# A change to a kernel

A Trainium2 kernel in raw Bass. Each change is traced through the code before it is run; then its result is given, and at the end why.

## The inputs

From the reference program:

~~~python
kernel_name = 'mk_seq_postln_d1_jaxref_r8_3d1109'
~~~

The reference program's inputs, by name, type and shape:

~~~text
L0_attn_x: float32 [4, 256, 256]
L0_attn_w_in: float32 [1280, 256]
L0_attn_w_out: float32 [256, 256]
L0_ffn_gate_w: float32 [64, 256]
L0_ffn_experts_w1: float32 [64, 176, 256]
L0_ffn_experts_w2: float32 [64, 256, 176]
L0_ffn_shared_gate_up: float32 [704, 256]
L0_ffn_shared_down: float32 [256, 352]
~~~

## The kernel

This version passes the check below. Parts that the changes do not touch are left out, as marked.

~~~python
from contextlib import ExitStack
import concourse.bass as bass
from concourse import mybir
P = 128
F32 = mybir.dt.float32
BF16 = mybir.dt.bfloat16
U32 = mybir.dt.uint32
I32 = mybir.dt.int32
ALU = mybir.AluOpType
ACT = mybir.ActivationFunctionType
AX_X = mybir.AxisListType.X
B, S, D = 4, 256, 256
T = B * S
TT = T // P
TB = S // P
DC = D // P
HEADS, HD, CHUNK = 16, 16, 64
E, I, K = 64, 176, 6
IH = I // 2
SI = 2 * I
SM = [128, 128, 96]
RMS_EPS, LN_EPS = 1.1920928955078125e-07, 1e-5
RMAX = T // P
NTILE = RMAX * E
MT = E
XW = D + E
U = 8
LAG = 6
MAGIC = 12582912.0
C_ID, C_TRI, C_ONE, C_IOTA, C_TOK = 0, 128, 256, 384, 448
C_HS, C_JM, C_TWO, C_EPS, C_RMS, C_PAD = 456, 488, 489, 490, 491, 492
C_HX = C_PAD + P
C_END = C_HX + 2 * P
QA, QK, QV, QQ, QG = 3, 1, 2, 0, 4
def build(nc, x_tok, x_t, w_in, w_out, gate, w1, w2, gu, down, const, out):
    x1_dram = nc.dram_tensor("x1_rows", [T + P, XW], F32).ap()
    table_dram = nc.dram_tensor("slot_tokens", [NTILE, P], F32).ap()
    sum_dram = [nc.dram_tensor(f"sum{i}", [T + P, D], F32).ap() for i in range(2)]
    with ExitStack() as ctx:
        def sb(name, shape, dt=F32):
            return ctx.enter_context(nc.sbuf_tensor(name, shape, dt))
        def sem(name):
            return ctx.enter_context(nc.semaphore(name))
        bank = [ctx.enter_context(nc.psum_tensor(f"bank{i}", [P, 512], F32)) for i in range(8)]
        cst = sb("cst", [P, C_END])
# ... lines 46 to 50 left out
        guw = sb("guw", [P, DC, 2 * SI])
        downw = sb("downw", [P, 3, D])
        tri = sb("tri", [P, P], BF16)
        ones = sb("ones", [P, P], BF16)
        half = sb("half", [P, S])
        zero = sb("zero", [P, NTILE])
        W = DC * S
        shared_mem = sb("shared_mem", [P, max(18 * W, U * (3 * D + I))])
        (av0, av1, kk0, kk1, vv0, vv1, qq0, qq1, gg0, gg1, sq, first, carry, pref, rp, wk, st, yT) = [
            shared_mem[:, i * W:(i + 1) * W] for i in range(18)]
        av, kk, vv, qq, gg = (av0, av1), (kk0, kk1), (vv0, vv1), (qq0, qq1), (gg0, gg1)
# ... lines 62 to 65 left out
        mv = sb("mv", [P, TB, 2])
        ve = sb("ve", [P, TB])
        rstd = sb("rstd", [P, TB])
        x1 = sb("x1", [P, TT, D])
        x1T = sb("x1T", [P, DC, T])
# ... lines 71 to 93 left out
        tidf = sb("tidf", [MT, 1])
# ... lines 95 to 97 left out
        over_slots = sb("over_slots", [MT, P])
        gidx = sb("gidx", [P, E], U32)
        over_gidx = sb("over_gidx", [P, MT], U32)
        gcur = sb("gcur", [P, U], U32)
        sg = [sb(f"sg{i}", [P, 512]) for i in range(2)]
        hsh = sb("hsh", [P, 3, T])
        w1r = sb("w1r", [P, U, DC * I])
# ... lines 105 to 110 left out
        loaded = [sem(f"loaded{i}") for i in range(9)]
        LX, LXT, LWIN, LWOUT, LGATE, LGU, LDN, LCST, LDN2 = range(9)
        proj_ready = sem("proj_ready")
        evac = sem("evac")
# ... lines 115 to 118 left out
        qscale_used = sem("qscale_used")
        y_ready = sem("y_ready")
        attn_ready = sem("attn_ready")
        attn_used = sem("attn_used")
        var_ready = sem("var_ready")
        rstd_ready = sem("rstd_ready")
        x1_ready = sem("x1_ready")
        x1_stored = sem("x1_stored")
        x1t_ready = sem("x1t_ready")
        x1t_copied = sem("x1t_copied")
# ... lines 129 to 133 left out
        scattered = sem("scattered")
        zero_ready = sem("zero_ready")
        table_zeroed = sem("table_zeroed")
        half_ready = sem("half_ready")
        tri_ready = sem("tri_ready")
        exp_ready = sem("exp_ready")
        sh_gu_ready = sem("sh_gu_ready")
        sh_silu_ready = sem("sh_silu_ready")
        sh_h_ready = sem("sh_h_ready")
        sh_y_ready = sem("sh_y_ready")
        sh_y_used = sem("sh_y_used")
        cnt_ready = sem("cnt_ready")
        tid_ready = sem("tid_ready")
        trow_ready = sem("trow_ready")
# ... lines 148 to 151 left out
        gcur_ready = sem("gcur_ready")
        pool_turn = sem("pool_turn")
# ... lines 154 to 160 left out
        added = [sem(f"added{u}") for u in range(U)]
# ... lines 162 to 185 left out
        y_copied = sem("y_copied")
# ... lines 187 to 191 left out
        def wait_from(eng, s, base, off):
            if isinstance(base, int) and base + off <= 0:
                return
            eng.wait_ge(s, base + off)
        block = ctx.enter_context(nc.Block())
        @block.sync
        def _(sp):
            sp.dma_start(xT[:], x_t.rearrange("(c p) t -> p c t", p=P)).then_inc(loaded[LXT], 16)
            sp.dma_start(win[:], w_in.rearrange("(c p) n -> p c n", p=P)).then_inc(loaded[LWIN], 16)
            sp.dma_start(cst[:], const).then_inc(loaded[LCST], 16)
            sp.dma_start(wout[:], w_out.rearrange("(c p) n -> p c n", p=P)).then_inc(loaded[LWOUT], 16)
            sp.dma_start(xtok[:], x_tok.rearrange("(t p) d -> p t d", p=P)).then_inc(loaded[LX], 16)
            sp.dma_start(gatew[:], gate.rearrange("(c p) n -> p c n", p=P)).then_inc(loaded[LGATE], 16)
            sp.wait_ge(loaded[LCST], 16)
            sp.dma_start(table_dram.rearrange("(n p) c -> p n c", p=P),
                         cst[:, None, C_PAD:C_PAD + P].broadcast_to([P, NTILE // P, P])).then_inc(table_zeroed, 16)
            sp.wait_ge(zero_ready, 1)
            sp.dma_start(x1_dram[T:T + P, :], zero[:, 0:XW]).then_inc(pads_stored, 16)
            sp.dma_start(sum_dram[0][T:T + P, :], zero[:, 0:D]).then_inc(pads_stored, 16)
            sp.dma_start(sum_dram[1].rearrange("(n p) d -> p n d", p=P),
                         zero[:, None, 0:D].broadcast_to([P, TT + 1, D])).then_inc(pads_stored, 16)
            sp.dma_start(guw[:], gu.rearrange("(c p) n -> p c n", p=P)).then_inc(loaded[LGU], 16)
            sp.dma_start(downw[:, 0:2, :], down[0:2 * P].rearrange("(c p) n -> p c n", p=P)).then_inc(loaded[LDN], 16)
            sp.dma_start(downw[0:SM[2], 2, :], down[2 * P:SI]).then_inc(loaded[LDN2], 16)
            def load_weights(u, expert):
                sp.dma_start(w1r[:, u, :], w1[bass.ds(expert * P, P), :]).then_inc(w_ready[u], 16)
                sp.dma_start(w2r[:, u, :], w2[bass.ds(expert * IH, IH), :]).then_inc(w_ready[u], 16)
            for j in range(U):
                load_weights(j, j)
            for b in range(B):
                sp.wait_ge(x1_ready, b + 1)
                sp.dma_start(x1_dram[b * S:(b + 1) * S, 0:D].rearrange("(t p) d -> p t d", p=P),
                             x1[:, b * TB:(b + 1) * TB, :]).then_inc(x1_stored, 16)
            sp.wait_ge(cw_ready, 1)
            sp.dma_start(x1_dram[0:T, D:XW].rearrange("(t p) e -> p t e", p=P), cw[:]).then_inc(cw_stored, 16)
            sp.wait_ge(scattered, 16 * TT * K)
            sp.dma_start(slots[:], table_dram[0:E, :]).then_inc(slots_loaded, 16)
            sp.wait_ge(sh_y_used, TT)
            sp.dma_start(sum_dram[0][0:T].rearrange("(t p) d -> p t d", p=P), x1[:]).then_inc(base_stored, 16)
            with sp.Fori(0, E // U - 1) as g:
                for u in range(U):
                    sp.wait_ge(ymm_ready, U * g + u + 1)
                    sp.wait_ge(w_ready[u], 32 * g + 32)
                    load_weights(u, U * g + U + u)
            over = sp.value_load(meta[0:1, MT:MT + 1], min_val=0, max_val=MT)
            with sp.If(over > 0):
                sp.wait_ge(ymm_ready, E)
                with sp.Fori(0, over) as n:
                    tile = sp.value_load(meta[0:1, bass.ds(n, 1)], min_val=E, max_val=NTILE - 1)
                    expert = sp.snap(tile % E)
                    sp.dma_start(w1r[:, 0, :], w1[bass.ds(expert * P, P), :]).then_inc(over_w, 16)
                    sp.dma_start(w2r[:, 0, :], w2[bass.ds(expert * IH, IH), :]).then_inc(over_w, 16)
                    sp.wait_ge(over_added, 16 * n + 16)
                    sp.sem_inc(sp_turn, 1)
            sp.wait_ge(routed_done, 1)
            for b in range(B):
                for dst, src in ((x1, sum_dram[0]), (xtok, sum_dram[1])):
                    sp.dma_start(dst[:, b * TB:(b + 1) * TB, :],
                                 src[b * S:(b + 1) * S].rearrange("(t p) d -> p t d", p=P)).then_inc(sum_loaded[b], 16)
            for t in range(TT):
                sp.wait_ge(fin_ready, t + 1)
                sp.dma_start(out[t * P:(t + 1) * P, :], x1[:, t, :]).then_inc(out_stored, 16)
            sp.wait_ge(out_stored, 16 * TT)
        @block.gpsimd
        def _(pool):
            nc.gpsimd.memset(zero[:], 0.0).then_inc(zero_ready, 1)
            nc.gpsimd.memset(half[:], -0.5).then_inc(half_ready, 1)
            pool.wait_ge(half_ready, 1)
            for t in range(B + 3):
                if 0 <= t - 1 < B:
                    pool.wait_ge(var_ready, t)
                    if t > 1:
                        pool.wait_ge(x1_ready, t - 1)
                    nc.gpsimd.tensor_tensor(rstd[:], ve[:], half[:, 0:TB], ALU.pow).then_inc(rstd_ready, 1)
                if 0 <= t - 3 < B:
                    b = t - 3
                    pool.wait_ge(slot_ready, b + 1)
                    if b == 0:
                        pool.wait_ge(table_zeroed, 16)
                        pool.wait_ge(loaded[LCST], 16)
                    for n in range(b * TB * K, (b + 1) * TB * K):
                        t_ = n // K
                        nc.gpsimd.indirect_dma_start(
                            table_dram.rearrange("a b -> (a b)").rearrange("(n o) -> n o", o=1),
                            bass.IndirectOffsetOnAxis(ap=slot[:, n:n + 1], axis=0),
                            cst[:, C_TOK + t_:C_TOK + t_ + 1], None).then_inc(scattered, 16)
            pool.wait_ge(gidx_ready, 1)
            pool.wait_ge(x1_stored, 16 * B)
            pool.wait_ge(cw_stored, 16)
            pool.wait_ge(pads_stored, 48)
            def gather(g, off):
                u = off % U
                if off >= U:
                    pool.wait_ge(added[u], 16 * (g + off // U))
                    pool.sem_inc(pool_turn, 1)
                nc.gpsimd.tensor_copy(gcur[:, u:u + 1], gidx[:, bass.ds(U * g + off, 1)]).then_inc(gcur_ready, 1)
                pool.wait_ge(gcur_ready, U * g + off + 1)
                pool.sem_inc(pool_turn, 1)
                nc.gpsimd.indirect_dma_start(xg[:, u, :], None, x1_dram,
                                             bass.IndirectOffsetOnAxis(ap=gcur[:, u:u + 1], axis=0)
                                             ).then_inc(xg_ready[u], 16)
            def add(g, off):
                u, before = off % U, off - 2
                if before >= 0:
                    pool.wait_ge(added[before % U], 16 * (g + before // U + 1))
                pool.wait_ge(y_copied, U * g + off + 1)
                pool.sem_inc(pool_turn, 1)
                nc.gpsimd.indirect_dma_start(sum_dram[u % 2], bass.IndirectOffsetOnAxis(ap=gcur[:, u:u + 1], axis=0),
                                             ysb[:, u, :], None, compute_op=ALU.add).then_inc(added[u], 16)
            for s in range(2 * U):
                gather(0, s)
                if s == LAG:
                    pool.wait_ge(base_stored, 16)
                if s >= LAG:
                    add(0, s - LAG)
            with pool.Fori(0, E // U - 2) as g:
                for s in range(2 * U, 3 * U):
                    gather(g, s)
                    add(g, s - LAG)
            for s in range(E, E + LAG):
                add(0, s - LAG)
            for u in range(U):
                pool.wait_ge(added[u], 16 * (E // U))
            pool.wait_ge(meta_ready, 2)
            over = pool.value_load(meta[0:1, MT:MT + 1], min_val=0, max_val=MT)
            with pool.If(over > 0):
                nc.gpsimd.indirect_dma_start(over_slots[:], None, table_dram,
                                             bass.IndirectOffsetOnAxis(ap=tidu[:, 0:1], axis=0)).then_inc(over_rows, 16)
                pool.wait_ge(over_gidx_ready, 1)
                with pool.Fori(0, over) as n:
                    nc.gpsimd.tensor_copy(gcur[:, 0:1], over_gidx[:, bass.ds(n, 1)]).then_inc(over_gcur, 1)
                    pool.wait_ge(over_gcur, n + 1)
                    pool.sem_inc(pool_turn, 1)
# ... lines 325 to 328 left out
                    nc.gpsimd.indirect_dma_start(sum_dram[0], bass.IndirectOffsetOnAxis(ap=gcur[:, 0:1], axis=0),
                                                 ysb[:, 0, :], None, compute_op=ALU.add).then_inc(over_added, 16)
                    pool.wait_ge(over_added, 16 * n + 16)
                    pool.sem_inc(pool_turn, 1)
            pool.sem_inc(routed_done, 1)
        @block.scalar
        def _(act):
            act.wait_ge(loaded[LCST], 16)
            for t in range(B + 2):
                if t < B:
                    i = t % 2
                    if t >= 2:
                        act.wait_ge(y_ready, t - 1)
                    act.wait_ge(proj_ready, 5 * t + 1)
                    nc.scalar.activation(av[i][:], bank[QA][:], ACT.Sigmoid, bias=cst[:, C_TWO:C_TWO + 1]).then_inc(evac, 1)
                    act.wait_ge(proj_ready, 5 * t + 2)
                    nc.scalar.activation(kk[i][:], bank[QK][:], ACT.Tanh).then_inc(evac, 1)
                    act.wait_ge(proj_ready, 5 * t + 3)
                    nc.scalar.activation(vv[i][:], bank[QV][:], ACT.Copy).then_inc(evac, 1)
                    act.wait_ge(proj_ready, 5 * t + 4)
                    if t > 0:
# ... lines 350 to 353 left out
                    nc.scalar.activation(gg[i][:], bank[QG][:], ACT.Sigmoid).then_inc(evac, 1)
                    act.wait_ge(sumsq_ready, t + 1)
                    if t > 0:
                        act.wait_ge(rsq_ready, t)
                    nc.scalar.activation(msq[:], bank[6][0:HEADS, 0:S], ACT.Sqrt,
                                         bias=cst[0:HEADS, C_RMS:C_RMS + 1]).then_inc(msq_ready, 1)
                if 0 <= t - 2 < B:
                    b = t - 2
                    act.wait_ge(x1t_ready, b + 1)
                    nc.scalar.activation(x1T[:, :, b * S:(b + 1) * S],
                                         bank[7][:].rearrange("p (c t) -> p c t", c=DC), ACT.Copy).then_inc(x1t_copied, 1)
            act.wait_ge(mask_ready, B)
            nc.scalar.activation(ex[:], lg[:], ACT.Exp).then_inc(exp_ready, 1)
            for n in range(6):
                m = SM[n // 2]
                act.wait_ge(sh_gu_ready, 2 * n + 1)
                if n >= 2:
                    act.wait_ge(sh_h_ready, n - 1)
                nc.scalar.activation(sg[n % 2][0:m, :], bank[n % 2][0:m, :], ACT.Silu).then_inc(sh_silu_ready, 1)
            def silu(g, off):
                u = off % U
                act.wait_ge(h_ready, U * g + off + 1)
                wait_from(act, ht_ready, U * g, off - (U - 1))
                nc.scalar.activation(hs[:, u, :], bank[2 + u % 2][:, 0:I], ACT.Silu).then_inc(silu_ready, 1)
            def weigh_y(g, off):
                u = off % U
                act.wait_ge(ymm_ready, U * g + off + 1)
                nc.scalar.activation(ysb[:, u, :], bank[6 + u % 2][:, 0:D], ACT.Copy,
                                     scale=xg[:, u, bass.ds(U * g + D + off, 1)]).then_inc(y_copied, 1)
            for s in range(2 * U):
                if s >= 1:
# ... lines 385 to 405 left out
            for t in range(TT):
                act.wait_ge(fvar_ready, t + 1)
                nc.scalar.activation(fstd[:, t:t + 1], fvar[:, t:t + 1], ACT.Sqrt,
                                     bias=cst[:, C_EPS:C_EPS + 1]).then_inc(fstd_ready, 1)
        @block.tensor
        def _(pe):
            mm, tp = nc.tensor.matmul, nc.tensor.transpose
            pe.wait_ge(loaded[LXT], 16)
            pe.wait_ge(loaded[LWIN], 16)
            for t in range(B + 3):
                if 0 <= t - 3 < B:
                    b = t - 3
                    pe.wait_ge(mask_ready, b + 1)
# ... lines 419 to 481 left out
                        last = mm(bank[6][:, c * S:(c + 1) * S], cst[0:HEADS, C_HX + c * P:C_HX + (c + 1) * P],
                                  rsq[:], start=True, stop=True)
                    last.then_inc(qscale_ready, 1)
            pe.wait_ge(rank_used, B)
            for k in range(TT):
                last = mm(bank[5][:, 0:E], ones[:], mask[:, k, :], start=(k == 0), stop=(k == TT - 1))
            last.then_inc(cnt_ready, 1)
            pe.wait_ge(loaded[LGU], 16)
            pe.wait_ge(evac, 6 * B)
            for n in range(6):
                m, half_ = SM[n // 2], n % 2
                if n >= 2:
                    pe.wait_ge(sh_h_ready, n - 1)
                for part, bk in ((0, n % 2), (1, 2 + n % 2)):
                    col = part * SI + (n // 2) * P
                    for c in range(DC):
                        last = mm(bank[bk][0:m, :], guw[:, c, col:col + m], x1T[:, c, half_ * 512:(half_ + 1) * 512],
                                  start=(c == 0), stop=(c == DC - 1))
                    last.then_inc(sh_gu_ready, 1)
                if n == 0:
                    pe.wait_ge(tid_ready, 2)
                    mm(bank[7][0:1, 0:MT], tidf[:, 0:1], cst[0:MT, C_ID:C_ID + MT],
                       start=True, stop=True).then_inc(trow_ready, 1)
            pe.wait_ge(loaded[LDN], 16)
            pe.wait_ge(loaded[LDN2], 16)
            pe.wait_ge(sh_h_ready, 6)
            pe.wait_ge(qscale_used, B)
            for t in range(TT):
                bk = 4 if t % 2 == 0 else 6
                if t >= 2:
                    pe.wait_ge(sh_y_used, t - 1)
                for n, m in enumerate(SM):
                    last = mm(bank[bk][:, 0:D], hsh[0:m, n, t * P:(t + 1) * P], downw[0:m, n, :],
                              start=(n == 0), stop=(n == 2))
                last.then_inc(sh_y_ready, 1)
            pe.wait_ge(slots_loaded, 16)
            pe.wait_ge(meta_ready, 2)
            tp(bank[7][:, 0:E], slots[:], cst[0:E, C_ID:C_ID + E]).then_inc(slots_turned, 1)
            pe.wait_ge(sh_y_used, TT)
            pe.wait_ge(gidx_ready, 1)
            def turn_x(g, off):
                u = off % U
                pe.wait_ge(xg_ready[u], 16 * (g + off // U + 1))
                wait_from(pe, xt_copied, U * g, off - 1)
                for c in range(DC):
                    last = tp(bank[u % 2][:, c * P:(c + 1) * P], xg[:, u, c * P:(c + 1) * P], ident)
                last.then_inc(xt_ready, 1)
            def up(g, off):
                u = off % U
                pe.wait_ge(w_ready[u], 32 * (g + off // U + 1))
                wait_from(pe, silu_ready, U * g, off - 1)
                pe.wait_ge(xt_copied, U * g + off + 1)
                for c in range(DC):
                    last = mm(bank[2 + u % 2][:, 0:I], xgT[:, u, c * P:(c + 1) * P],
                              w1r[:, u, c * I:(c + 1) * I], start=(c == 0), stop=(c == DC - 1))
                last.then_inc(h_ready, 1)
            def turn_h(g, off):
                u = off % U
                wait_from(pe, ht_copied, U * g, off - 1)
                pe.wait_ge(silu_ready, U * g + off + 1)
                for c in range(2):
                    last = tp(bank[4 + u % 2][0:IH, c * P:(c + 1) * P], hs[:, u, c * IH:(c + 1) * IH], ident)
                last.then_inc(ht_ready, 1)
            def down_(g, off):
                u = off % U
                wait_from(pe, y_copied, U * g, off - 1)
                pe.wait_ge(ht_copied, U * g + off + 1)
                for c in range(2):
                    last = mm(bank[6 + u % 2][:, 0:D], hT[0:IH, u, c * P:(c + 1) * P],
                              w2r[:, u, c * D:(c + 1) * D], start=(c == 0), stop=(c == 1))
                last.then_inc(ymm_ready, 1)
# ... lines 553 to 598 left out
        def _(dve):
            v = nc.vector
            steps = [0]
            def link(ins):
                steps[0] += 1
                ins.then_inc(dstep, 1)
                dve.wait_ge(dstep, steps[0])
# ... lines 606 to 608 left out
            link(v.memset(carry.rearrange(grid, c=DC, s=CHUNK)[:, :, 0, 0:1], 0.0))
            dve.wait_ge(loaded[LCST], 16)
            v.tensor_copy(tri[:], cst[:, C_TRI:C_TRI + P]).then_inc(tri_ready, 1)
            v.tensor_copy(ones[:], cst[:, C_ONE:C_ONE + P]).then_inc(tri_ready, 1)
            def recurrence(b):
                i = b % 2
                a, k_, v_, q_, g_ = av[i], kk[i], vv[i], qq[i], gg[i]
                starts = a[:].rearrange("p (n s) -> p n s", s=CHUNK)[:, :, 0]
                dve.wait_ge(evac, 6 * b + 1)
                link(v.tensor_scalar(a[:], a[:], 0.6, 0.9995, ALU.max, ALU.min))
                link(v.tensor_copy(first.rearrange("p (n s) -> p n s", s=CHUNK)[:, :, 0], starts))
                link(v.memset(starts, 0.0))
                link(v.tensor_tensor_scan(pref, a[:], first, 0.0, ALU.mult, ALU.add))
                link(v.tensor_scalar(rp, pref, 1e-6, None, ALU.max))
                link(v.reciprocal(rp, rp))
                dve.wait_ge(evac, 6 * b + 3)
                link(v.tensor_tensor(wk, k_[:], v_[:], ALU.mult))
                link(v.tensor_tensor(wk, wk, rp, ALU.mult))
                link(v.tensor_copy(carry.rearrange(grid, c=DC, s=CHUNK)[:, :, 1:, 0],
                                   pref.rearrange(grid, c=DC, s=CHUNK)[:, :, 0:S // CHUNK - 1, CHUNK - 1]))
                link(v.tensor_tensor_scan(st, carry, wk, 0.0, ALU.mult, ALU.add))
                dve.wait_ge(msq_ready, b + 1)
                if b > 0:
                    dve.wait_ge(qscale_ready, b)
                v.reciprocal(rsq[:], msq[:]).then_inc(rsq_ready, 1)
                link(v.tensor_tensor(st, pref, st, ALU.mult))
                dve.wait_ge(evac, 6 * b + 5)
                dve.wait_ge(qscale_ready, b + 1)
                v.tensor_tensor(wk, q_[:], bank[6][:], ALU.mult).then_inc(qscale_used, 1)
                dve.wait_ge(qscale_used, b + 1)
                link(v.tensor_tensor(wk, wk, st, ALU.mult))
                link(v.tensor_tensor(wk, wk, v_[:], ALU.subtract))
                dve.wait_ge(evac, 6 * b + 6)
                link(v.tensor_tensor(wk, wk, g_[:], ALU.mult))
                if b > 0:
                    dve.wait_ge(attn_ready, b)
                v.tensor_tensor(yT, wk, v_[:], ALU.add).then_inc(y_ready, 1)
            def norm(b):
                dve.wait_ge(attn_ready, b + 1)
                dve.wait_ge(loaded[LX], 16)
                link(v.tensor_tensor(res[:], bank[7][:].rearrange("p (t d) -> p t d", t=TB),
                                     xtok[:, b * TB:(b + 1) * TB, :], ALU.add))
                for i in range(TB):
                    link(v.bn_stats(bst[:, i, :], res[:, i, :]))
                for i in range(TB):
                    link(v.bn_aggr(mv[:, i, :], bst[:, i, :]))
                v.tensor_scalar(ve[:], mv[:, :, 1], LN_EPS, None, ALU.add).then_inc(var_ready, 1)
                dve.wait_ge(rstd_ready, b + 1)
                for i in range(TB):
                    ins = v.tensor_scalar(x1[:, b * TB + i, :], res[:, i, :], mv[:, i, 0:1], rstd[:, i:i + 1],
                                          ALU.subtract, ALU.mult)
                    if i < TB - 1:
                        link(ins)
                ins.then_inc(x1_ready, 1)
            def choose(b):
                dve.wait_ge(logit_ready, b + 1)
                t0, t1 = b * TB, (b + 1) * TB
                link(v.tensor_copy(lg[:, t0:t1, :], bank[5][:, 0:TB * E].rearrange("p (t e) -> p t e", t=TB)))
                for t in range(t0, t1):
                    link(v.max(top[:, t, :], lg[:, t, :]))
                for t in range(t0, t1):
                    link(v.max_index(topi[:, t, :], top[:, t, :], lg[:, t, :]))
                link(v.tensor_copy(topf[:, t0:t1, :], topi[:, t0:t1, :]))
                for i, t in enumerate(range(t0, t1)):
                    link(v.tensor_tensor(oneh[:, i * K:(i + 1) * K, :],
                                         cst[:, None, C_IOTA:C_IOTA + E].broadcast_to([P, K, E]),
                                         topf[:, t, 0:K, None].broadcast_to([P, K, E]), ALU.is_equal))
                for i, t in enumerate(range(t0, t1)):
                    link(v.tensor_scalar(lg[:, t, :], lg[:, t, :], top[:, t, 0:1], None, ALU.subtract))
                for t in range(t0, t1):
                    i = t - t0
                    with nc.allow_low_precision(reason="zeros and ones are exact in bfloat16"):
                        ins = v.tensor_reduce(mask[:, t, :], oneh[:, i * K:(i + 1) * K, :].rearrange("p k e -> p e k"),
                                              AX_X, ALU.add)
                    if t < t1 - 1:
                        link(ins)
                ins.then_inc(mask_ready, 1)
            def place(b):
                t0, t1 = b * TB, (b + 1) * TB
                dve.wait_ge(rank_ready, b + 1)
                for i in range(TB):
                    ins = v.tensor_tensor(prod[:, i * K:(i + 1) * K, :], oneh[:, i * K:(i + 1) * K, :],
                                          bank[5][:, None, 128 + i * E:128 + (i + 1) * E].broadcast_to([P, K, E]),
                                          ALU.mult)
                    if i < TB - 1:
                        link(ins)
                ins.then_inc(rank_used, 1)
                dve.wait_ge(rank_used, b + 1)
                link(v.tensor_reduce(rsel[:], prod[:], AX_X, ALU.add))
                link(v.tensor_scalar(rfl[:], rsel[:], 1.0 / P, -63.5 / P, ALU.mult, ALU.add))
                link(v.tensor_scalar(rfl[:], rfl[:], MAGIC, -MAGIC, ALU.add, ALU.add))
                link(v.scalar_tensor_tensor(sbase[:], rfl[:], float((E - 1) * P), rsel[:], ALU.mult, ALU.add))
                v.scalar_tensor_tensor(slot[:, t0 * K:t1 * K].rearrange("p (t k) -> p t k", k=K),
                                       topf[:, t0:t1, 0:K], float(P),
                                       sbase[:].rearrange("p (t k) -> p t k", k=K),
                                       ALU.mult, ALU.add).then_inc(slot_ready, 1)
            for t in range(B + 3):
                if 0 <= t - 3 < B:
                    place(t - 3)
                if t < B:
                    recurrence(t)
                if 0 <= t - 1 < B:
                    norm(t - 1)
                if 0 <= t - 2 < B:
                    choose(t - 2)
            dve.wait_ge(exp_ready, 1)
            dve.wait_ge(mask_ready, B)
            link(v.tensor_reduce(den[:], ex[:], AX_X, ALU.add))
            link(v.reciprocal(rden[:], den[:]))
# ... lines 718 to 720 left out
            link(v.reciprocal(rden[:], den[:]))
            v.tensor_tensor(cw[:], ex[:], rden[:, :, None].broadcast_to([P, TT, E]), ALU.mult).then_inc(cw_ready, 1)
            dve.wait_ge(cnt_ready, 1)
            link(v.tensor_copy(cnt[:], bank[5][:, 0:E]))
            for r in range(1, RMAX):
                link(v.tensor_scalar(over[:, r - 1, :], cnt[:], float(P * r), None, ALU.is_gt))
            NO = (RMAX - 1) * E
# ... lines 728 to 730 left out
            link(v.tensor_reduce(osum[:], olt[:], AX_X, ALU.add))
            v.tensor_scalar(tidf[:], osum[0:MT, :], float(E), float(NTILE - 1), ALU.add, ALU.min).then_inc(tid_ready, 1)
            dve.wait_ge(tid_ready, 1)
            v.tensor_copy(tidu[:], tidf[:]).then_inc(tid_ready, 1)
            v.tensor_copy(meta[0:1, MT:MT + 1], opre[0:1, NO - 1:NO]).then_inc(meta_ready, 1)
            dve.wait_ge(trow_ready, 1)
            v.tensor_copy(meta[0:1, 0:MT], bank[7][0:1, 0:MT]).then_inc(meta_ready, 1)
            for n in range(6):
                m, half_ = SM[n // 2], n % 2
                dve.wait_ge(sh_gu_ready, 2 * n + 2)
                dve.wait_ge(sh_silu_ready, n + 1)
                v.tensor_tensor(hsh[0:m, n // 2, half_ * 512:(half_ + 1) * 512], sg[n % 2][0:m, :],
                                bank[2 + n % 2][0:m, :], ALU.mult).then_inc(sh_h_ready, 1)
            for t in range(TT):
                bk = 4 if t % 2 == 0 else 6
                dve.wait_ge(sh_y_ready, t + 1)
                dve.wait_ge(x1_stored, 16 * B)
                v.tensor_tensor(x1[:, t, :], x1[:, t, :], bank[bk][:, 0:D], ALU.add).then_inc(sh_y_used, 1)
            dve.wait_ge(slots_turned, 1)
            v.tensor_copy(gidx[:], bank[7][:, 0:E]).then_inc(gidx_ready, 1)
            def keep_x(g, off):
                u = off % U
                wait_from(dve, h_ready, U * g, off - (U - 1))
                dve.wait_ge(xt_ready, U * g + off + 1)
                v.tensor_copy(xgT[:, u, :], bank[u % 2][:, 0:D]).then_inc(xt_copied, 1)
            def keep_h(g, off):
                u = off % U
                wait_from(dve, ymm_ready, U * g, off - (U - 1))
                dve.wait_ge(ht_ready, U * g + off + 1)
                v.tensor_copy(hT[0:IH, u, :], bank[4 + u % 2][0:IH, 0:2 * P]).then_inc(ht_copied, 1)
# ... lines 761 to 780 left out
            def finish(t):
                dve.wait_ge(fstd_ready, t + 1)
                link(v.reciprocal(fstd[:, t:t + 1], fstd[:, t:t + 1]))
                v.tensor_scalar(x1[:, t, :], x1[:, t, :], fmv[:, t, 0:1], fstd[:, t:t + 1],
                                ALU.subtract, ALU.mult).then_inc(fin_ready, 1)
# ... lines 786 to 814 left out
def kernel(**inputs):
# ... lines 816 to 835 left out
    aps = [nc.dram_tensor(k, a.shape, F32, kind="ExternalInput").ap() for k, a in arrays.items()]
    out = nc.dram_tensor("out", [T, D], F32, kind="ExternalOutput").ap()
# ... lines 838 to 841 left out
~~~

## The check

Each version is built for the chip and then run in the instruction-level simulator with its race detector on. The run must end, and the outputs must be finite and agree with the reference within bounds. A version can fail by a data race, a semaphore race, a deadlock, NaN or inf, wrong values, a read of memory that it has not written, or a refusal by the build. The simulator fills memory that was never written with NaN and refuses most reads of bytes that still belong to an earlier tile.

## Change 1, to the kernel above

~~~diff
--- before.py
+++ after.py
@@ -52,7 +52,6 @@
         downw = sb("downw", [P, 3, D])
         tri = sb("tri", [P, P], BF16)
         ones = sb("ones", [P, P], BF16)
-        half = sb("half", [P, S])
         zero = sb("zero", [P, NTILE])
         W = DC * S
         shared_mem = sb("shared_mem", [P, max(18 * W, U * (3 * D + I))])
@@ -98,7 +97,7 @@
         over_slots = sb("over_slots", [MT, P])
         gidx = sb("gidx", [P, E], U32)
         over_gidx = sb("over_gidx", [P, MT], U32)
-        gcur = sb("gcur", [P, U], U32)
+        gcur = sb("gcur", [P, 2 * U], U32)
         sg = [sb(f"sg{i}", [P, 512]) for i in range(2)]
         hsh = sb("hsh", [P, 3, T])
         w1r = sb("w1r", [P, U, DC * I])
@@ -134,7 +133,10 @@
         scattered = sem("scattered")
         zero_ready = sem("zero_ready")
         table_zeroed = sem("table_zeroed")
-        half_ready = sem("half_ready")
+        kv_ready = sem("kv_ready")
+        gated_q_ready = sem("gated_q_ready")
+        gated_v_ready = sem("gated_v_ready")
+        rest_ready = sem("rest_ready")
         tri_ready = sem("tri_ready")
         exp_ready = sem("exp_ready")
         sh_gu_ready = sem("sh_gu_ready")
@@ -255,14 +257,18 @@
         @block.gpsimd
         def _(pool):
             nc.gpsimd.memset(zero[:], 0.0).then_inc(zero_ready, 1)
-            nc.gpsimd.memset(half[:], -0.5).then_inc(half_ready, 1)
-            pool.wait_ge(half_ready, 1)
             for t in range(B + 3):
-                if 0 <= t - 1 < B:
-                    pool.wait_ge(var_ready, t)
-                    if t > 1:
-                        pool.wait_ge(x1_ready, t - 1)
-                    nc.gpsimd.tensor_tensor(rstd[:], ve[:], half[:, 0:TB], ALU.pow).then_inc(rstd_ready, 1)
+                if t < B:
+                    i = t % 2
+                    pool.wait_ge(evac, 6 * t + 3)
+                    nc.gpsimd.tensor_tensor(kk[i], kk[i], vv[i], ALU.mult).then_inc(kv_ready, 1)
+                    pool.wait_ge(evac, 6 * t + 6)
+                    nc.gpsimd.tensor_tensor(qq[i], qq[i], gg[i], ALU.mult).then_inc(gated_q_ready, 1)
+                    pool.wait_ge(gated_q_ready, t + 1)
+                    nc.gpsimd.tensor_tensor(gg[i], gg[i], vv[i], ALU.mult).then_inc(gated_v_ready, 1)
+                    pool.wait_ge(kv_ready, t + 1)
+                    pool.wait_ge(gated_v_ready, t + 1)
+                    nc.gpsimd.tensor_tensor(vv[i], vv[i], gg[i], ALU.subtract).then_inc(rest_ready, 1)
                 if 0 <= t - 3 < B:
                     b = t - 3
                     pool.wait_ge(slot_ready, b + 1)
@@ -279,24 +285,32 @@
             pool.wait_ge(x1_stored, 16 * B)
             pool.wait_ge(cw_stored, 16)
             pool.wait_ge(pads_stored, 48)
+            def number(g, off):
+                if off >= 2 * U:
+                    for i in range(4):
+                        pool.wait_ge(added[(off + i) % U], 16 * (2 * g + off // U - 1))
+                    pool.sem_inc(pool_turn, 1)
+                c = off % (2 * U)
+                nc.gpsimd.tensor_copy(gcur[:, c:c + 4], gidx[:, bass.ds(2 * U * g + off, 4)]).then_inc(gcur_ready, 1)
+                pool.wait_ge(gcur_ready, 2 * U // 4 * g + off // 4 + 1)
+                pool.sem_inc(pool_turn, 1)
             def gather(g, off):
-                u = off % U
+                if off % 4 == 0:
+                    number(g, off)
+                u, c = off % U, off % (2 * U)
                 if off >= U:
-                    pool.wait_ge(added[u], 16 * (g + off // U))
+                    pool.wait_ge(y_copied, 2 * U * g + off - U + 1)
                     pool.sem_inc(pool_turn, 1)
-                nc.gpsimd.tensor_copy(gcur[:, u:u + 1], gidx[:, bass.ds(U * g + off, 1)]).then_inc(gcur_ready, 1)
-                pool.wait_ge(gcur_ready, U * g + off + 1)
-                pool.sem_inc(pool_turn, 1)
                 nc.gpsimd.indirect_dma_start(xg[:, u, :], None, x1_dram,
-                                             bass.IndirectOffsetOnAxis(ap=gcur[:, u:u + 1], axis=0)
+                                             bass.IndirectOffsetOnAxis(ap=gcur[:, c:c + 1], axis=0)
                                              ).then_inc(xg_ready[u], 16)
             def add(g, off):
-                u, before = off % U, off - 2
+                u, c, before = off % U, off % (2 * U), off - 2
                 if before >= 0:
-                    pool.wait_ge(added[before % U], 16 * (g + before // U + 1))
-                pool.wait_ge(y_copied, U * g + off + 1)
+                    pool.wait_ge(added[before % U], 16 * (2 * g + before // U + 1))
+                pool.wait_ge(y_copied, 2 * U * g + off + 1)
                 pool.sem_inc(pool_turn, 1)
-                nc.gpsimd.indirect_dma_start(sum_dram[u % 2], bass.IndirectOffsetOnAxis(ap=gcur[:, u:u + 1], axis=0),
+                nc.gpsimd.indirect_dma_start(sum_dram[u % 2], bass.IndirectOffsetOnAxis(ap=gcur[:, c:c + 1], axis=0),
                                              ysb[:, u, :], None, compute_op=ALU.add).then_inc(added[u], 16)
             for s in range(2 * U):
                 gather(0, s)
@@ -304,12 +318,12 @@
                     pool.wait_ge(base_stored, 16)
                 if s >= LAG:
                     add(0, s - LAG)
-            with pool.Fori(0, E // U - 2) as g:
-                for s in range(2 * U, 3 * U):
+            with pool.Fori(0, E // (2 * U) - 1) as g:
+                for s in range(2 * U, 4 * U):
                     gather(g, s)
                     add(g, s - LAG)
             for s in range(E, E + LAG):
-                add(0, s - LAG)
+                add(E // (2 * U) - 1, s - LAG - (E - 2 * U))
             for u in range(U):
                 pool.wait_ge(added[u], 16 * (E // U))
             pool.wait_ge(meta_ready, 2)
@@ -334,6 +348,13 @@
         @block.scalar
         def _(act):
             act.wait_ge(loaded[LCST], 16)
+            def shared_gate(half):
+                for n in range(3 * half, 3 * half + 3):
+                    m = SM[n % 3]
+                    act.wait_ge(sh_gu_ready, 2 * n + 1)
+                    if n >= 2:
+                        act.wait_ge(sh_h_ready, n - 1)
+                    nc.scalar.activation(sg[n % 2][0:m, :], bank[n % 2][0:m, :], ACT.Silu).then_inc(sh_silu_ready, 1)
             for t in range(B + 2):
                 if t < B:
                     i = t % 2
@@ -362,14 +383,16 @@
                     act.wait_ge(x1t_ready, b + 1)
                     nc.scalar.activation(x1T[:, :, b * S:(b + 1) * S],
                                          bank[7][:].rearrange("p (c t) -> p c t", c=DC), ACT.Copy).then_inc(x1t_copied, 1)
+                if 0 <= t - 1 < B:
+                    act.wait_ge(var_ready, t)
+                    if t > 1:
+                        act.wait_ge(x1_ready, t - 1)
+                    nc.scalar.activation(rstd[:], ve[:], ACT.Sqrt, bias=cst[:, C_EPS:C_EPS + 1]).then_inc(rstd_ready, 1)
+                if t == B:
+                    shared_gate(0)
             act.wait_ge(mask_ready, B)
             nc.scalar.activation(ex[:], lg[:], ACT.Exp).then_inc(exp_ready, 1)
-            for n in range(6):
-                m = SM[n // 2]
-                act.wait_ge(sh_gu_ready, 2 * n + 1)
-                if n >= 2:
-                    act.wait_ge(sh_h_ready, n - 1)
-                nc.scalar.activation(sg[n % 2][0:m, :], bank[n % 2][0:m, :], ACT.Silu).then_inc(sh_silu_ready, 1)
+            shared_gate(1)
             def silu(g, off):
                 u = off % U
                 act.wait_ge(h_ready, U * g + off + 1)
@@ -377,6 +400,8 @@
                 nc.scalar.activation(hs[:, u, :], bank[2 + u % 2][:, 0:I], ACT.Silu).then_inc(silu_ready, 1)
             def weigh_y(g, off):
                 u = off % U
+                if off >= U:
+                    act.wait_ge(added[u], 16 * (g + off // U))
                 act.wait_ge(ymm_ready, U * g + off + 1)
                 nc.scalar.activation(ysb[:, u, :], bank[6 + u % 2][:, 0:D], ACT.Copy,
                                      scale=xg[:, u, bass.ds(U * g + D + off, 1)]).then_inc(y_copied, 1)
@@ -412,6 +437,34 @@
             mm, tp = nc.tensor.matmul, nc.tensor.transpose
             pe.wait_ge(loaded[LXT], 16)
             pe.wait_ge(loaded[LWIN], 16)
+            def shared_up(half):
+                pe.wait_ge(loaded[LGU], 16)
+                pe.wait_ge(evac, 6 * B)
+                pe.wait_ge(x1t_copied, B // 2 * (half + 1))
+                for n in range(3 * half, 3 * half + 3):
+                    m = SM[n % 3]
+                    if n >= 2:
+                        pe.wait_ge(sh_h_ready, n - 1)
+                    for part, bk in ((0, n % 2), (1, 2 + n % 2)):
+                        col = part * SI + (n % 3) * P
+                        for c in range(DC):
+                            last = mm(bank[bk][0:m, :], guw[:, c, col:col + m],
+                                      x1T[:, c, half * (T // 2):(half + 1) * (T // 2)],
+                                      start=(c == 0), stop=(c == DC - 1))
+                        last.then_inc(sh_gu_ready, 1)
+            def shared_down(half):
+                pe.wait_ge(loaded[LDN], 16)
+                pe.wait_ge(loaded[LDN2], 16)
+                pe.wait_ge(sh_h_ready, 3 * (half + 1))
+                pe.wait_ge(qscale_used, B)
+                for t in range(TT // 2 * half, TT // 2 * (half + 1)):
+                    bk = 4 if t % 2 == 0 else 6
+                    if t >= 2:
+                        pe.wait_ge(sh_y_used, t - 1)
+                    for n, m in enumerate(SM):
+                        last = mm(bank[bk][:, 0:D], hsh[0:m, n, t * P:(t + 1) * P], downw[0:m, n, :],
+                                  start=(n == 0), stop=(n == 2))
+                    last.then_inc(sh_y_ready, 1)
             for t in range(B + 3):
                 if 0 <= t - 3 < B:
                     b = t - 3
@@ -482,41 +535,22 @@
                         last = mm(bank[6][:, c * S:(c + 1) * S], cst[0:HEADS, C_HX + c * P:C_HX + (c + 1) * P],
                                   rsq[:], start=True, stop=True)
                     last.then_inc(qscale_ready, 1)
+                if t == B:
+                    shared_up(0)
+                if t == B + 1:
+                    shared_down(0)
             pe.wait_ge(rank_used, B)
             for k in range(TT):
                 last = mm(bank[5][:, 0:E], ones[:], mask[:, k, :], start=(k == 0), stop=(k == TT - 1))
             last.then_inc(cnt_ready, 1)
-            pe.wait_ge(loaded[LGU], 16)
-            pe.wait_ge(evac, 6 * B)
-            for n in range(6):
-                m, half_ = SM[n // 2], n % 2
-                if n >= 2:
-                    pe.wait_ge(sh_h_ready, n - 1)
-                for part, bk in ((0, n % 2), (1, 2 + n % 2)):
-                    col = part * SI + (n // 2) * P
-                    for c in range(DC):
-                        last = mm(bank[bk][0:m, :], guw[:, c, col:col + m], x1T[:, c, half_ * 512:(half_ + 1) * 512],
-                                  start=(c == 0), stop=(c == DC - 1))
-                    last.then_inc(sh_gu_ready, 1)
-                if n == 0:
-                    pe.wait_ge(tid_ready, 2)
-                    mm(bank[7][0:1, 0:MT], tidf[:, 0:1], cst[0:MT, C_ID:C_ID + MT],
-                       start=True, stop=True).then_inc(trow_ready, 1)
-            pe.wait_ge(loaded[LDN], 16)
-            pe.wait_ge(loaded[LDN2], 16)
-            pe.wait_ge(sh_h_ready, 6)
-            pe.wait_ge(qscale_used, B)
-            for t in range(TT):
-                bk = 4 if t % 2 == 0 else 6
-                if t >= 2:
-                    pe.wait_ge(sh_y_used, t - 1)
-                for n, m in enumerate(SM):
-                    last = mm(bank[bk][:, 0:D], hsh[0:m, n, t * P:(t + 1) * P], downw[0:m, n, :],
-                              start=(n == 0), stop=(n == 2))
-                last.then_inc(sh_y_ready, 1)
+            shared_up(1)
+            pe.wait_ge(tid_ready, 2)
+            mm(bank[7][0:1, 0:MT], tidf[:, 0:1], cst[0:MT, C_ID:C_ID + MT],
+               start=True, stop=True).then_inc(trow_ready, 1)
             pe.wait_ge(slots_loaded, 16)
             pe.wait_ge(meta_ready, 2)
             tp(bank[7][:, 0:E], slots[:], cst[0:E, C_ID:C_ID + E]).then_inc(slots_turned, 1)
+            shared_down(1)
             pe.wait_ge(sh_y_used, TT)
             pe.wait_ge(gidx_ready, 1)
             def turn_x(g, off):
@@ -612,7 +646,7 @@
             v.tensor_copy(ones[:], cst[:, C_ONE:C_ONE + P]).then_inc(tri_ready, 1)
             def recurrence(b):
                 i = b % 2
-                a, k_, v_, q_, g_ = av[i], kk[i], vv[i], qq[i], gg[i]
+                a, kv, rest, gated_q = av[i], kk[i], vv[i], qq[i]
                 starts = a[:].rearrange("p (n s) -> p n s", s=CHUNK)[:, :, 0]
                 dve.wait_ge(evac, 6 * b + 1)
                 link(v.tensor_scalar(a[:], a[:], 0.6, 0.9995, ALU.max, ALU.min))
@@ -621,9 +655,8 @@
                 link(v.tensor_tensor_scan(pref, a[:], first, 0.0, ALU.mult, ALU.add))
                 link(v.tensor_scalar(rp, pref, 1e-6, None, ALU.max))
                 link(v.reciprocal(rp, rp))
-                dve.wait_ge(evac, 6 * b + 3)
-                link(v.tensor_tensor(wk, k_[:], v_[:], ALU.mult))
-                link(v.tensor_tensor(wk, wk, rp, ALU.mult))
+                dve.wait_ge(kv_ready, b + 1)
+                link(v.tensor_tensor(wk, kv, rp, ALU.mult))
                 link(v.tensor_copy(carry.rearrange(grid, c=DC, s=CHUNK)[:, :, 1:, 0],
                                    pref.rearrange(grid, c=DC, s=CHUNK)[:, :, 0:S // CHUNK - 1, CHUNK - 1]))
                 link(v.tensor_tensor_scan(st, carry, wk, 0.0, ALU.mult, ALU.add))
@@ -632,17 +665,15 @@
                     dve.wait_ge(qscale_ready, b)
                 v.reciprocal(rsq[:], msq[:]).then_inc(rsq_ready, 1)
                 link(v.tensor_tensor(st, pref, st, ALU.mult))
-                dve.wait_ge(evac, 6 * b + 5)
+                dve.wait_ge(gated_q_ready, b + 1)
                 dve.wait_ge(qscale_ready, b + 1)
-                v.tensor_tensor(wk, q_[:], bank[6][:], ALU.mult).then_inc(qscale_used, 1)
+                v.tensor_tensor(wk, gated_q, bank[6][:], ALU.mult).then_inc(qscale_used, 1)
                 dve.wait_ge(qscale_used, b + 1)
                 link(v.tensor_tensor(wk, wk, st, ALU.mult))
-                link(v.tensor_tensor(wk, wk, v_[:], ALU.subtract))
-                dve.wait_ge(evac, 6 * b + 6)
-                link(v.tensor_tensor(wk, wk, g_[:], ALU.mult))
+                dve.wait_ge(rest_ready, b + 1)
                 if b > 0:
                     dve.wait_ge(attn_ready, b)
-                v.tensor_tensor(yT, wk, v_[:], ALU.add).then_inc(y_ready, 1)
+                v.tensor_tensor(yT, wk, rest, ALU.add).then_inc(y_ready, 1)
             def norm(b):
                 dve.wait_ge(attn_ready, b + 1)
                 dve.wait_ge(loaded[LX], 16)
@@ -652,8 +683,9 @@
                     link(v.bn_stats(bst[:, i, :], res[:, i, :]))
                 for i in range(TB):
                     link(v.bn_aggr(mv[:, i, :], bst[:, i, :]))
-                v.tensor_scalar(ve[:], mv[:, :, 1], LN_EPS, None, ALU.add).then_inc(var_ready, 1)
+                v.tensor_copy(ve[:], mv[:, :, 1]).then_inc(var_ready, 1)
                 dve.wait_ge(rstd_ready, b + 1)
+                link(v.reciprocal(rstd[:], rstd[:]))
                 for i in range(TB):
                     ins = v.tensor_scalar(x1[:, b * TB + i, :], res[:, i, :], mv[:, i, 0:1], rstd[:, i:i + 1],
                                           ALU.subtract, ALU.mult)
@@ -702,6 +734,19 @@
                                        topf[:, t0:t1, 0:K], float(P),
                                        sbase[:].rearrange("p (t k) -> p t k", k=K),
                                        ALU.mult, ALU.add).then_inc(slot_ready, 1)
+            def shared_h(half):
+                for n in range(3 * half, 3 * half + 3):
+                    m = SM[n % 3]
+                    dve.wait_ge(sh_gu_ready, 2 * n + 2)
+                    dve.wait_ge(sh_silu_ready, n + 1)
+                    v.tensor_tensor(hsh[0:m, n % 3, half * (T // 2):(half + 1) * (T // 2)], sg[n % 2][0:m, :],
+                                    bank[2 + n % 2][0:m, :], ALU.mult).then_inc(sh_h_ready, 1)
+            def add_shared(half):
+                dve.wait_ge(x1_stored, 16 * B)
+                for t in range(TT // 2 * half, TT // 2 * (half + 1)):
+                    dve.wait_ge(sh_y_ready, t + 1)
+                    v.tensor_tensor(x1[:, t, :], x1[:, t, :], bank[4 if t % 2 == 0 else 6][:, 0:D],
+                                    ALU.add).then_inc(sh_y_used, 1)
             for t in range(B + 3):
                 if 0 <= t - 3 < B:
                     place(t - 3)
@@ -711,6 +756,10 @@
                     norm(t - 1)
                 if 0 <= t - 2 < B:
                     choose(t - 2)
+                if t == B:
+                    shared_h(0)
+                if t == B + 2:
+                    add_shared(0)
             dve.wait_ge(exp_ready, 1)
             dve.wait_ge(mask_ready, B)
             link(v.tensor_reduce(den[:], ex[:], AX_X, ALU.add))
@@ -735,19 +784,10 @@
             v.tensor_copy(meta[0:1, MT:MT + 1], opre[0:1, NO - 1:NO]).then_inc(meta_ready, 1)
             dve.wait_ge(trow_ready, 1)
             v.tensor_copy(meta[0:1, 0:MT], bank[7][0:1, 0:MT]).then_inc(meta_ready, 1)
-            for n in range(6):
-                m, half_ = SM[n // 2], n % 2
-                dve.wait_ge(sh_gu_ready, 2 * n + 2)
-                dve.wait_ge(sh_silu_ready, n + 1)
-                v.tensor_tensor(hsh[0:m, n // 2, half_ * 512:(half_ + 1) * 512], sg[n % 2][0:m, :],
-                                bank[2 + n % 2][0:m, :], ALU.mult).then_inc(sh_h_ready, 1)
-            for t in range(TT):
-                bk = 4 if t % 2 == 0 else 6
-                dve.wait_ge(sh_y_ready, t + 1)
-                dve.wait_ge(x1_stored, 16 * B)
-                v.tensor_tensor(x1[:, t, :], x1[:, t, :], bank[bk][:, 0:D], ALU.add).then_inc(sh_y_used, 1)
+            shared_h(1)
             dve.wait_ge(slots_turned, 1)
             v.tensor_copy(gidx[:], bank[7][:, 0:E]).then_inc(gidx_ready, 1)
+            add_shared(1)
             def keep_x(g, off):
                 u = off % U
                 wait_from(dve, h_ready, U * g, off - (U - 1))
~~~

### Trace

1. Hunks in order.
- `half` tile removed; `gcur` widened to `[P, 2 * U]`.
- `half_ready` removed; `kv_ready`, `gated_q_ready`, `gated_v_ready`, `rest_ready` added.
- Pool: the pow for `rstd` goes; three in-place products on `kk/qq/gg[i]` and an in-place subtract on `vv[i]` come.
- Pool: `number` fills four `gcur` columns; `gather` waits `y_copied`; the loop steps by 16 tiles.
- ACT: `shared_gate(half)`, called at `t == B` and after the loop; Sqrt into `rstd`; `weigh_y` waits `added[u]`.
- PE: `shared_up`, `shared_down`; half 0 at `t == B` and `t == B + 1`, half 1 after the loop; the `tidf` matmul moves. Banks 0-3, 4, 6, 7.
- DVE: `recurrence` uses the Pool's products; `norm` takes a reciprocal; `shared_h(0)` at `t == B`, `add_shared(0)` at `t == B + 2`, half 1 later.

2. Pool products. Are the source bytes there, and are the in-place writes ordered? For t=0, `evac` 3 covers A, K and V in the printed order, and `evac` 6 covers the gate and everything ACT did before it. `gg*vv` overwrites gg after `gated_q_ready` t+1, and `vv - gg` overwrites vv after both `kv_ready` and `gated_v_ready`. DVE reads kk after `kv_ready`, qq after `gated_q_ready`, vv after `rest_ready`. All operands are fp32 SBUF, legal for GpSimd. The Trainium skill's GPSIMD page says consecutive Pool instructions are no barrier between cores; here the semaphores are waited anyway.
ACT refills slot i at t=2 after `y_ready` 1; that yT op came after `rest_ready` 1, which stands behind all Pool products of b=0. At t=3 the same holds with b=1. Ordered.

3. Algebra: the old value is (q·s·st − v)·g + v. The new one is q·g·s·st + (v − v·g). Equal.

4. `rstd`. ACT writes Sqrt(ve + cst EPS), the same constant column as `fstd` uses. DVE waits `rstd_ready` b+1, inverts in place through `link`, then reads. For t=2 ACT waits `x1_ready` 1, so b=0's reads are over. `ve` is rewritten only after the previous `rstd_ready`. The new ACT position follows the `x1t_ready` t-1 wait; whether PE's transpose of b=t-2 precedes its attention output of b=t-1 is in left-out lines, so the verdict does not lean on it.

5. `shared_up(0)`, PE t=4. Waits: `evac` 24 frees banks 0-4 as projection targets, `x1t_copied` 2 gives x1T columns 0..511, both reached from ACT t=2 and t=3. n=0: banks 0,2; n=1: banks 1,3; n=2: `sh_h_ready` 1, banks 0,2, m=96. Who consumes? ACT at t=4 runs `shared_gate(0)` after `rstd` of b=3. DVE at t=4 runs place(1), norm(3), choose(2), then `shared_h(0)`. Those need PE work of t=4, expected before the appended `shared_up(0)`. `sh_h_ready` reaches 3. The half 0 up-projection drains.

6. `shared_down(0)`, PE t=5. Waits: `loaded[LDN]`, `loaded[LDN2]`, `sh_h_ready` 3, `qscale_used` 4. All reachable. Tiles t=0..3:
- t=0: bank 4, `sh_y_ready` 1.
- t=1: bank 6, `sh_y_ready` 2.
- t=2: `pe.wait_ge(sh_y_used, t - 1)` needs `sh_y_used` 1.
- t=3: would need 2.
Which instruction gives `sh_y_used` its first increment? Only `add_shared`, and its first call is `if t == B + 2: add_shared(0)`, DVE iteration 6. Can DVE get there while PE stands in iteration 5?

7. DVE after iteration 4. Iteration 5: `place(2)` waits `rank_ready` 3; PE iteration 5 opens with the b=2 branch. `choose(3)` waits `logit_ready` 4, work of PE t=5 ahead of the appended `shared_down(0)`. It ends with `mask_ready` 4. Iteration 6 runs in the printed order: `if 0 <= t - 3 < B: place(t - 3)` first, so `place(3)` executes `dve.wait_ge(rank_ready, b + 1)`, value 4. `add_shared(0)` is below it.

8. Who raises `rank_ready` to 4? The rank matmuls for b=3 use the masks of b=3, and PE takes them under `b = t - 3` after `pe.wait_ge(mask_ready, b + 1)`, thus at t=6 with value 4. The exact increment is in the left-out lines, but the reader of mask 3 cannot precede that wait, and t=6 follows the `shared_down(0)` of t=5 in PE program order. The skill's tensor-engine page says matmuls start and complete in program order; only weight loads are pulled ahead. A queue wait on `sh_y_used` holds everything behind it.

9. The cycle with numbers: PE at t=5, tile 2, waits `sh_y_used` 1 (now 0). DVE at t=6, `place(3)`, waits `rank_ready` 4 (now 3). PE would raise it only at t=6. Neither moves. Could the earlier value of `sh_y_used` be nonzero? No other increment is printed on DVE before iteration 6. Two banks allow two tiles ahead, and half 0 has four tiles, so the slack is short by two. In the old code both sides ran after the loops, so nothing of this kind stood between them.

10. The others: ACT passes t=5 and waits for `mask_ready` 4, gets it, does Exp, then stops in `shared_gate(1)` at n=3 on `sh_gu_ready` 7 (now 6). Pool stops on `slot_ready` 4. SP stops on `cw_ready`, since DVE never reaches it. No engine can break the cycle.

11. Remaining places, briefly. `number`: off=16, g=0 waits `added[0..3]` ≥16, tiles 0-3, whose adds were issued by s=9. off=20 waits `added[4..7]` ≥16, adds issued by s=13. off=24 waits `added[0..3]` ≥32, tiles 8-11, issued by s=17. The columns are free at each refill. `gcur_ready` at g=0, off=16: 0+4+1=5, after four copies, right. Middle trip g=1, off=16: 4+4+1=9, right. Tail: g=3, E=64: s=64 gives off 58-48=10, tile 58, right. `gather` overwrites xg after `y_copied` of tile off-8, whose ACT scale read is the last. `weigh_y` holds ysb by `added[u]`: tile 8 needs `added[0]` 16, issued at s=6. No fault here. SBUF shrinks by about 1 KiB on balance.

12. Weighing. The cross-wait of step 9 depends on no timing; it happens on every schedule, before the routed phase begins. No race was found ahead of it in the printed lines. The forecast is that the run stops with PE and DVE waiting on each other.

Verdict before the run: it deadlocks (chance of passing: 3 in 100).

### Result

The version deadlocked.

~~~text
DeadlockException: Deadlock detected!
simulate(): machine quiescent with 47 timeline(s) still parked — deadlock:
  core 0 I-1158: parked on SemWait { wait: SyncWait { sync_type: semaphore, id: 139, ant_name: Some("sh_gu_ready"), wait_mode: sem_ge_imm, wait_value: Some(7), wait_reg: None }, receive_overhead_ns: 4 }
  core 0 I-1711: parked on SemWait { wait: SyncWait { sync_type: semaphore, id: 143, ant_name: Some("sh_y_used"), wait_mode: sem_ge_imm, wait_value: Some(1), wait_reg: None }, receive_overhead_ns: 29 }
  core 0 I-2645: parked on SemWait { wait: SyncWait { sync_type: semaphore, id: 127, ant_name: Some("rank_ready"), wait_mode: sem_ge_imm, wait_value: Some(4), wait_reg: None }, receive_overhead_ns: 7 }
[cut]
~~~

## Trying a fix

Step 9 found it: `sh_y_used` 1 is PE in `shared_down(0)`, `rank_ready` 4 DVE in `place(3)`. The same slip follows: PE's `shared_up(1)`, n=5, needs `sh_h_ready` 4, but `shared_h(1)` stands behind `trow_ready`, raised after `shared_up(1)`. Each producer must precede the opposing wait.

~~~diff
--- before.py
+++ after.py
@@ -538,5 +538,5 @@
                 if t == B:
                     shared_up(0)
-                if t == B + 1:
+                if t == B + 2:
                     shared_down(0)
             pe.wait_ge(rank_used, B)
@@ -783,7 +783,7 @@
             v.tensor_copy(tidu[:], tidf[:]).then_inc(tid_ready, 1)
             v.tensor_copy(meta[0:1, MT:MT + 1], opre[0:1, NO - 1:NO]).then_inc(meta_ready, 1)
+            shared_h(1)
             dve.wait_ge(trow_ready, 1)
             v.tensor_copy(meta[0:1, 0:MT], bank[7][0:1, 0:MT]).then_inc(meta_ready, 1)
-            shared_h(1)
             dve.wait_ge(slots_turned, 1)
             v.tensor_copy(gidx[:], bank[7][:, 0:E]).then_inc(gidx_ready, 1)
~~~

PE now reaches the b=3 branch before `shared_down(0)`, so `place(3)` ends and `add_shared(0)` drains banks 4 and 6. `shared_h(1)` drains `shared_up(1)` before DVE needs the `tidf` matmul. No count or space changes. The remaining risk is the routed phase, which the failing run never reached: its `number` waits and `gcur` columns agree on recount, and ACT's wait on `added` orders later increments. Chance of passing: 85 in 100.

The patched version passed the check.

The run confirms that both hunks together remove the stop; neither ran alone, so the need for the `shared_h(1)` hunk rests on the code, and the patched version was not run on a chip. The patch cures the fault. It gives up issuing the first half's down-projection in PE iteration 5. Calling `add_shared(0)` in DVE iteration 5, after `choose(3)`, would also break the first cycle.

## Why change 1 failed

The rule comes from the code: a wait blocks everything behind it in its queue, so the increment it needs must not lie behind it, nor behind another engine's wait that depends on it. Before the change, both engines ran the shared expert after their loops, and PE issued the `tidf` matmul at n == 0, ahead of the waits that need DVE's products. A chip would hang too: the Trainium skill's page on debugging hangs names unsatisfiable semaphore waits.

The trace in hindsight. The forecast of a deadlock was right; steps 6 to 9 decided it and hold, and step 10 foresaw where ACT stops. Step 8 rested partly on the left-out `rank_ready` increment, as it said, and step 4 left an order open. The failing run fits the first, and the patched version's pass supports the second in the simulator only.

One omission: step 11 never tested `shared_up(1)` against the DVE tail, so the trace named no second cycle. The section on the fix named it from the code; the failing run stopped before it.

To carry over. When a block split into halves moves into a software-pipelined loop on several engines, place each half's producer and consumer calls in every queue's order and check that each wait's increment lies neither behind that wait nor behind another wait that cannot end before it. After finding one cycle, repeat this for the other half and for single instructions moved past it.
